# A change to a kernel

A Trainium2 kernel in raw Bass. Each change is traced through the code before it is run; then its result is given, and at the end why.

## The inputs

The reference program's inputs, by name, type and shape:

~~~text
L0_attn_x: float32 [8, 512, 128]
L0_attn_ln_g: float32 [128]
L0_attn_ln_b: float32 [128]
L0_attn_w_xproj: float32 [128, 192]
L0_attn_w_dt: float32 [64, 128]
L0_attn_b_dt: float32 [128]
L0_attn_A_log: float32 [128, 64]
L0_attn_D_ssm: float32 [128]
L0_attn_w_ssm_out: float32 [128, 128]
L0_attn_wq: float32 [128, 128]
L0_attn_wk: float32 [128, 32]
L0_attn_wv: float32 [128, 32]
L0_attn_wo: float32 [128, 128]
L0_attn_rel_bias: float32 [65, 16]
L0_attn_w_wm: float32 [128, 128]
L0_attn_b_wm: float32 [128]
L0_attn_episodic: float32 [1, 512, 16]
L0_attn_w_dc1: float32 [16, 64]
L0_attn_b_dc1: float32 [64]
L0_attn_w_dc2: float32 [64, 128]
L0_attn_b_dc2: float32 [128]
L0_attn_w_imp: float32 [128, 1]
L0_attn_b_imp: float32 [1]
L0_attn_w_conv: float32 [128, 4]
L0_attn_b_conv: float32 [128]
L0_ffn_kernel: float32 [128, 128]
L0_ffn_bias: float32 [128]
L0_ffn_a: float32 [128, 16]
L0_ffn_b: float32 [16, 128]
~~~

## The kernel

This version passes the check below. Parts that the changes do not touch are left out, as marked.

~~~python
from contextlib import ExitStack
import concourse.bass as bass
from concourse import mybir
F32 = mybir.dt.float32
BF16 = mybir.dt.bfloat16
ALU = mybir.AluOpType
ACT = mybir.ActivationFunctionType
AX = mybir.AxisListType
NB = 8
L = 512
D = 128
NT = L // 128
H, KVH, HD = 16, 4, 8
REP = H // KVH
W = 32
NBLK = L // W
# ... lines 17 to 24 left out
EPS = 1e-5
# ... lines 26 to 30 left out
RW_ATTN, RW_SSM, RW_CONV, RW_MEM, MEM_MIX = 0.2, 0.45, 0.15, 0.2, 0.3
ROUND = 12582912.0
RELPAD = 160
PRE = {n: i for i, n in enumerate(["xaT", "xnT", "dtpre", "v", "B", "C", "q", "k"])}
MEM = {n: i for i, n in enumerate(["es0", "pt0", "conv", "es1", "es2", "pt1", "es3", "pt2", "pt3"])}
TAIL = {n: i for i, n in enumerate(["proj", "back", "zT", "ffn"])}
N_PRE, N_MEM, N_TAIL = len(PRE), len(MEM), len(TAIL)
JOB_AT = {13: ("t", "back"), 15: ("p", "xaT"), 17: ("p", "xnT"), 19: ("p", "dtpre"), 21: ("p", "v"),
          23: ("t", "zT"), 26: ("t", "ffn"), 30: ("m", "es0"), 34: ("p", "B"), 35: ("p", "C"), 37: ("m", "pt0"),
          40: ("m", "conv"), 43: ("m", "es1"), 47: ("m", "es2"), 51: ("m", "pt1"), 53: ("m", "es3"),
          57: ("m", "pt2"), 59: ("m", "pt3"), 60: ("p", "q"), 62: ("p", "k")}
EMPTY_LAG = 0
LAST_PROJECT = {60: (0, 1), 61: (2, 3), 62: (4, 5)}
# ... lines 44 to 62 stand in the diff
    return SCORES_AT.get(s - lag)
def memory_tile_at(s, lag):
# ... lines 65 to 71 stand in the diff
POOL_Q = 3
def on_pool(s):
    return s % 4 == 3 or s % 8 == 5
def products(s, pool):
# ... lines 76 to 78 left out
UNIT_PAIRS = UNITS // 2
N_PARTS_DMA = 9
SP = {n: i + 1 for i, n in enumerate(
    ["abs", "relu", "exp", "sum", "less", "ln", "lost", "log1p", "dt", "u", "hi", "r", "mid", "lo"])}
# ... lines 83 to 89 stand in the diff
def hybrid_block_kernel(nc, x, ln_g, ln_b, w_xproj, w_dt, b_dt, A_log, D_ssm, w_ssm_out, wq, wk, wv,
                        wo, rel_bias, w_wm, b_wm, episodic, w_dc1, b_dc1, w_dc2, b_dc2, w_conv,
                        b_conv, ffn_w, ffn_bias, ffn_a, ffn_b, rel_dram, out):
    ctx = ExitStack()
    with ctx:
        def sb(name, shape, dt=F32):
            return ctx.enter_context(nc.sbuf_tensor(name, shape, dt))
        def sem(name):
            return ctx.enter_context(nc.semaphore(name))
        bank = [ctx.enter_context(nc.psum_tensor(f"bank{i}", [128, 512], F32)) for i in range(8)]
        uP, yP, sP, ptP, jobP = bank[0:4], bank[4], bank[5], bank[6], bank[7]
# ... lines 101 to 107 stand in the diff
        w_B2 = sb("w_B2", [D, 2, NS])
        w_C2 = sb("w_C2", [D, 2, NS])
        w_dt_s = sb("w_dt_s", [DTR, D])
        wq_s = sb("wq_s", [D, H * HD])
# ... lines 112 to 140 left out
        fa = sb("fa", [D, RANK])
        faT = sb("faT", [RANK, D])
        fb = sb("fb", [RANK, D])
        bias_row = sb("bias_row", [1, D])
# ... lines 145 to 153 stand in the diff
        xaT = [sb(f"xaT{p}", [D, LP]) for p in range(2)]
        xnT = sb("xnT", [D, L])
        B2 = [sb(f"B2_{p}", [128, L]) for p in range(2)]
        C2 = [sb(f"C2_{p}", [128, L]) for p in range(2)]
        sp_e, sp_r = (t[:, :, :].rearrange("p t d -> p (t d)") for t in (xn, xa))
# ... lines 159 to 173 left out
        q4 = sb("q4", [128, NBLK, REP, W])
        k4 = sb("k4", [128, KVH, LP])
        vw = sb("vw", [3 * W, NBLK, KVH, HD])
# ... lines 177 to 186 left out
        ao_q = sb("ao_q", [128, NBLK, KVH * HD])
# ... lines 188 to 197 left out
        fT = sb("fT", [D, L])
        x1 = sb("x1", [128, NT, D])
        outb = sb("outb", [128, NT, D])
        st2 = sb("st2", [128, NT, 6])
# ... lines 202 to 207 stand in the diff
        w_first, w_in = sem("w_first"), sem("w_in")
        a_in = sem("a_in")
        rel_out, bias_in = sem("rel_out"), sem("bias_in")
        bias_done = sem("bias_done")
        pool_zeros = sem("pool_zeros")
        w_scaled = sem("w_scaled")
        const_ready = sem("const_ready")
        pt_clean = sem("pt_clean")
        init = sem("init")
        u_ready = sem("u_ready")
        exp_done, dbx_done, scan_done = sem("exp_done"), sem("dbx_done"), sem("scan_done")
        prod_done, red_done, y_evac = sem("prod_done"), sem("red_done"), sem("y_evac")
        s_ready, s_max = sem("s_ready"), sem("s_max")
# ... lines 221 to 227 stand in the diff
        parts_in, v_in = sem("parts_in"), sem("v_in")
        rows_out = sem("rows_out")
        wide_in = [sem(f"wide_in{c}") for c in range(SLOTS)]
        urows_out, uodd_out, gbx_done = sem("urows_out"), sem("uodd_out"), sem("gbx_done")
        uwide_in = [sem(f"uwide_in{c}") for c in range(U_SLOTS)]
        uodd_in = [sem(f"uodd_in{c}") for c in range(2)]
        head_tables = sem("head_tables")
        delta_weight = sem("delta_weight")
        m_max, m_exp, m_inv, m_diag = sem("m_max"), sem("m_exp"), sem("m_inv"), sem("m_diag")
        out_ready, out_done = sem("out_ready"), sem("out_done")
        COUNT = {"p": N_PRE, "m": N_MEM, "t": N_TAIL}
        INDEX = {"p": PRE, "m": MEM, "t": TAIL}
        def wait(eng, s, value):
            if isinstance(value, int) and value <= 0:
                return
            eng.wait_ge(s, value)
# ... lines 244 to 264 left out
        def first(B):
            return isinstance(B, int) and B == 0
        def last(B):
            return isinstance(B, int) and B == NB - 1
        INIT = {n: i + 1 for i, n in enumerate(
# ... lines 270 to 273 left out
        N_FIRST_DMA, N_W_DMA, N_WO_DMA = 13, 14, 16
        def softplus_step(eng, B, name):
            steps = {"lost": (sp_t, sp_t, sp_e, ALU.subtract),
                     "log1p": (sp_l, sp_l, sp_t, ALU.subtract),
                     "dt": (dtv, sp_l, sp_r, ALU.add),
                     "u": (uv, dtv, xnT, ALU.mult)}
# ... lines 280 to 295 left out
        def _(sp):
            def x_load(B, tile, landed):
                src = x[B] if isinstance(B, int) else x[bass.ds(B, 1)].rearrange("a l d -> (a l) d")
                sp.dma_start(tile[:, :, :], src.rearrange("(t p) d -> p t d", p=128)).then_inc(landed, 16)
            x_load(0, x_sb, x_in)
            n = 0
            for dst, src in ((g_col, column(ln_g)), (b_col, column(ln_b)), (w_dti[:, :], w_xproj[:, 0:DTR]),
# ... lines 303 to 306 left out
                sp.dma_start(dst, src).then_inc(w_first, 16)
# ... lines 308 to 318 left out
            def widen_u(B, p, m):
# ... lines 320 to 323 left out
                for j in range(2):
                    row = p * 64 + 4 * m + j
                    src = bass.AP(flat.tensor, flat.offset + row * L, [[0, 64], [2 * L, 2], [1, L]])
                    sp.dma_start(uwide[m % U_SLOTS][64 * j:64 * j + 64, :, :], src).then_inc(uwide_in[m % U_SLOTS], 16)
            def widen_odd(B, p, m):
# ... lines 329 to 332 left out
                for j in range(2):
                    row = p * 64 + 32 + 8 * m + 2 + j
                    src = bass.AP(flat.tensor, flat.offset + row * L, [[0, 64], [4 * L, 2], [1, L]])
                    sp.dma_start(uodd[m % 2][64 * j:64 * j + 64, :, :], src).then_inc(uodd_in[m % 2], 16)
            def widen(B, p, m):
# ... lines 338 to 340 left out
                flat = dt_rows.rearrange("a d t -> (a d t)")
                for j in range(2):
                    row = p * D + 64 * (m % 2) + 2 * (m // 2) + j
# ... lines 344 to 351 stand in the diff
                    elif not last(B):
                        widen(B + 1, 1 - p, m + SLOTS - UNIT_PAIRS)
                    if m % 4 == 3:
                        if m // 4 + U_SLOTS < GROUPS // 2:
                            widen_u(B, p, m // 4 + U_SLOTS)
                        elif not last(B):
                            widen_u(B + 1, 1 - p, m // 4 + U_SLOTS - GROUPS // 2)
                    if m % 8 == 7:
                        if m // 8 + 2 < 4:
                            widen_odd(B, p, m // 8 + 2)
                        elif not last(B):
# ... lines 363 to 365 left out
                    if m == ROWS_AT["residual"]:
                        x_load(B, x1, xres_in)
                    if m in VALUE_DMA_AT and not first(B):
                        window_values(B, VALUE_DMA_AT[m])
                    if not last(B):
# ... lines 371 to 374 left out
            def load_weights():
                n = 0
                for dst, src in ((bconv_col, column(b_conv)), (bwm_col, column(b_wm)), (bdc2_col, column(b_dc2)),
# ... lines 378 to 383 left out
                    sp.dma_start(dst, src).then_inc(w_in, 16)
                    n += 1
                assert n == N_W_DMA
            def load_output_weights():
                sp.wait_ge(wo_clean, 1)
                for c in range(4):
# ... lines 390 to 396 stand in the diff
                    sp.wait_ge(const_ready, 3)
                else:
                    wait(sp, u_ready, B * N_VEC + 3)
                for j, m in (divmod(n, 4) for n in which):
                    blocks = [n for n in range(NBLK) if 0 <= n - 1 + j < NBLK and (n - 1 + j) % 4 == m]
# ... lines 402 to 409 left out
            def bias_back():
                sp.wait_ge(rel_out, 16)
                flat = rel_dram.rearrange("h q k -> (h q k)")
                for r in range(REP):
                    src = bass.AP(flat.tensor, flat.offset + r * W * RELPAD + W,
                                  [[RELPAD - 1, W], [REP * W * RELPAD, KVH], [1, 3 * W]])
                    sp.dma_start(bias3[r * W:(r + 1) * W, 1, :, :], src).then_inc(bias_in, 16)
            def front(B, p):
# ... lines 418 to 428 left out
                for at in VALUE_DMA_AT.values():
                    window_values(B, at)
                load_output_weights()
            def store(B, p):
                wait(sp, out_ready, B + 1)
                dst = out[B] if isinstance(B, int) else out[bass.ds(B, 1)].rearrange("a l d -> (a l) d")
# ... lines 435 to 438 left out
        def _(act):
            def decay_rates():
# ... lines 441 to 446 left out
                act.wait_ge(init, INIT["A_e"])
                nc.scalar.activation(A_rep[:, :], A_rep[:, :], ACT.Copy, scale=-1.0).then_inc(init, 1)
                nc.scalar.activation(relpad[:, W:W + 2 * W + 1], bank[3][0:H, 0:2 * W + 1], ACT.Copy,
# ... lines 450 to 456 stand in the diff
                    act.wait_ge(init, INIT["hid"])
                    nc.scalar.activation(hidT, jobP[0:64, :], ACT.Gelu, bias=bdc1_col[:, :]).then_inc(init, 1)
                if s == 2:
# ... lines 460 to 462 left out
                    nc.scalar.activation(decTs[:, :], decT, ACT.Copy, scale=float(D) ** -0.5).then_inc(init, 1)
                if s == 3:
                    act.wait_ge(init, INIT["dec_t"])
                    nc.scalar.activation(dec_m[:, :, :].rearrange("p c d -> p (c d)"), jobP[:, :], ACT.Copy,
                                         scale=RW_MEM * MEM_MIX).then_inc(init, 1)
                    nc.scalar.activation(wf_abs[:, :], wf[:, :], ACT.Abs).then_inc(init, 1)
                if s == 5:
                    act.wait_ge(init, INIT["w_bc"])
                    nc.scalar.activation(wsc[:, 0:1], jobP[:, 0:1], ACT.Copy).then_inc(init, 1)
                if s == 6:
# ... lines 473 to 479 stand in the diff
                ins.then_inc(ln_step, 1)
            def normalise2(B):
                wait(act, l2_step, B * N_L2 + L2["nb"])
                wait(act, out_done, B * 16 + 1)
                for t in range(NT):
                    ins = nc.scalar.activation(z[:, t, :], x1[:, t, :], ACT.Identity, bias=nbz[:, t:t + 1],
                                               scale=rz[:, t:t + 1])
                ins.then_inc(l2_step, 1)
# ... lines 488 to 494 stand in the diff
                    ins = nc.scalar.activation(q4[:, :, r, :], job[:, :].rearrange("p (n q) -> p n q", q=W), ACT.Copy,
                                               scale=q_mask[:, r:r + 1])
                return ins
            def key_copies(half, job):
                for g in (2 * half, 2 * half + 1):
                    ins = nc.scalar.activation(k4[32 * g:32 * g + 32, g, HALO:HALO + L], job[32 * g:32 * g + 32, :],
                                               ACT.Copy)
# ... lines 502 to 505 left out
            def pre_job(name, B, p, front=False):
# ... lines 507 to 511 left out
                if name == "xaT":
                    ins = nc.scalar.activation(xaT[p][:, HALO:HALO + L], job[:, :], ACT.Copy)
                elif name == "xnT":
                    ins = nc.scalar.activation(xnT[:, :], job[:, :], ACT.Identity, bias=b_col, scale=g_col)
                elif name in "BC":
                    ins = nc.scalar.activation((B2 if name == "B" else C2)[p][:, :], job[:, :], ACT.Copy)
# ... lines 518 to 526 left out
                elif name == "v":
                    wait(act, v_in, B * 16 * N_V_DMA)
                    ins = nc.scalar.activation(v_tok[:, :, :, :].rearrange("p t g h -> p (t g) h"),
                                               job[:, 0:128].rearrange("p (a h) -> p a h", h=HD), ACT.Copy)
# ... lines 531 to 534 left out
            def softplus_exp(B):
                wait(act, sp_step, B * N_SP + SP["relu"])
                nc.scalar.activation(sp_e[:, :], sp_e[:, :], ACT.Exp, scale=-1.0).then_inc(sp_step, 1)
# ... lines 538 to 540 left out
                nc.scalar.activation(sp_t[:, :], sp_t[:, :], ACT.Copy, bias=-1.0).then_inc(sp_step, 1)
# ... lines 542 to 544 left out
            def high_parts(B):
                wait(act, parts_in, B * 16 * N_PARTS_DMA)
                wait(act, sp_step, B * N_SP + SP["u"])
                nc.scalar.activation(parts[:, 0, :], uv[:, :], ACT.Copy).then_inc(sp_step, 1)
            def mid_parts(B):
                wait(act, sp_step, B * N_SP + SP["r"])
                nc.scalar.activation(parts[:, 1, :], res[:, :], ACT.Copy).then_inc(sp_step, 1)
            def front(B, p):
                ln_apply(B)
                scale_xn(B)
                act.wait_ge(const_ready, 1)
                for name in PRE:
                    if name == "dtpre":
                        decay_rates()
                    if name == "B":
                        softplus_exp(B)
# ... lines 561 to 572 left out
            def unit_exp(B, s):
# ... lines 574 to 580 left out
                nc.scalar.activation(to, wide[m % SLOTS][:, s % 2, :], ACT.Exp,
                                     scale=A_rep[:, g:g + 1]).then_inc(exp_done, 1)
            def y_copy(B):
                wait(act, red_done, (B + 1) * GROUPS)
                nc.scalar.activation(yT[:, :], yP[:, :], ACT.Copy).then_inc(y_evac, 1)
            def probabilities(B, k, half):
                if half == 0:
                    wait(act, s_max, B * NBLK + k + 1)
                    wait(act, pt_ready, B * NBLK + k - 1)
                    wait(act, p_inv, B * NBLK + k - 3)
                for g in (2 * half, 2 * half + 1):
                    ins = nc.scalar.activation(prob[:, k % 2, g, :], s_sb[:, k % 2, g, :], ACT.Exp,
                                               bias=nmax[:, k % 2, g:g + 1], scale=-1.0,
# ... lines 594 to 596 left out
            def probT_copy(B, k):
                wait(act, pt_ready, B * NBLK + k + 1)
                wait(act, pv_ready, B * NBLK + k)
                nc.scalar.activation(probT[:, :, :].rearrange("p g t -> p (g t)"), ptP[0:3 * W, :], ACT.Copy) \
                    .then_inc(pt_evac, 1)
            def raw_copy(B, k):
                wait(act, pv_ready, B * NBLK + k + 1)
                wait(act, turned, B * NBLK + k - 1)
                nc.scalar.activation(ao_raw[:, k % 2, :], ptP[:, 0:128], ACT.Copy).then_inc(raw_evac, 1)
            def heads_copy(B):
                wait(act, heads_ready, B + 2)
                nc.scalar.activation(aoT[:, :, :, :].rearrange("p c r q -> p (c r q)"), ptP[:, :], ACT.Copy,
                                     scale=RW_ATTN).then_inc(heads_evac, 1)
# ... lines 610 to 618 left out
            def mem_diag(B, t):
                wait(act, m_inv, B * NT + t + 1)
                nc.scalar.activation(mdiag[:, t % 2, :], ident[:, :], ACT.Copy, scale=minv[:, t:t + 1]).then_inc(m_diag, 1)
            def memT_copy(B, t):
# ... lines 623 to 625 left out
                nc.scalar.activation(mprobT[:, :, t * 128:(t + 1) * 128],
                                     jobP[:, :].rearrange("p (c t) -> p c t", c=4), ACT.Copy).then_inc(done["m"], 1)
# ... lines 628 to 632 left out
            def conv_tanh(B):
                nc.scalar.activation(cv_a[:, :], cv_v[:, :], ACT.Tanh, scale=0.5).then_inc(cv_step, 1)
# ... lines 635 to 637 left out
            def zT_copy(B):
                wait_job(act, "t", B, "zT")
                nc.scalar.activation(zT[:, :], jobP[:, :], ACT.Copy).then_inc(done["t"], 1)
            def empty_job(fam, name, B, p):
                if fam == "p":
                    if not last(B):
                        pre_job(name, B + 1, 1 - p)
                elif name == "zT":
                    if not first(B):
                        zT_copy(B - 1)
                elif name == "conv":
# ... lines 649 to 655 stand in the diff
                    elif not last(B):
                        unit_exp(B + 1, s + AHEAD - UNITS)
                    if first(B):
                        setup_step(s - SETUP_AT)
                    else:
                        if s == 0:
                            heads_copy(B - 1)
                        if s == AT["y_copy"]:
                            y_copy(B - 1)
                        if s == AT["proj_copy"]:
                            proj_copy(B - 1)
                        if s == AT["normalise2"]:
                            normalise2(B - 1)
                    for half in range(2):
                        k = block_at(s, EXP_LAG[half])
                        if k is not None:
                            probabilities(B, k, half)
                    k = block_at(s, PT_COPY_LAG)
                    if k is not None:
                        probT_copy(B, k)
                    k = block_at(s, RAW_COPY_LAG)
                    if k is not None:
                        raw_copy(B, k)
                    t = memory_tile_at(s, M_EXP_LAG)
                    if t is not None:
                        mem_exp(B, t)
                    t = memory_tile_at(s, M_DIAG_LAG)
                    if t is not None:
# ... lines 684 to 687 left out
                    if fam == "p" and name in "qk" and not last(B):
                        second_half(name, B + 1)
                    if s == AT["tanh"]:
                        conv_tanh(B)
                    if not last(B):
                        if s == AT["ln_apply"]:
                            ln_apply(B + 1)
                        if s == AT["scale_xn"]:
                            scale_xn(B + 1)
                        if s == AT["softplus_exp"]:
                            softplus_exp(B + 1)
                        if s == AT["softplus_logs"]:
                            softplus_logs(B + 1)
                        if s == AT["high"]:
                            high_parts(B + 1)
                        if s == AT["mid"]:
                            mid_parts(B + 1)
            def tail(B, p):
# ... lines 706 to 708 left out
                normalise2(B)
# ... lines 710 to 712 left out
        def _(pe):
            mm = nc.tensor.matmul
            def transposes(srcs, rows, step, job=jobP):
                for c, src in enumerate(srcs):
                    ins = nc.tensor.transpose(job[0:rows, c * step:(c + 1) * step], src, ident[:, :])
# ... lines 718 to 720 left out
            pe.wait_ge(a_in, 16 * 3)
            nc.tensor.transpose(bank[2][:, 0:D], alog2[:, :, :].rearrange("p j n -> p (j n)"), ident[:, :]).then_inc(init, 1)
            nc.tensor.transpose(bank[3][0:H, 0:2 * W + 1], rel_raw[:, :], ident[0:2 * W + 1, 0:2 * W + 1]).then_inc(init, 1)
            pe.wait_ge(w_first, 16 * N_FIRST_DMA)
# ... lines 725 to 731 stand in the diff
                    pe.wait_ge(init, INIT["epi_c"])
                    mm(jobP[0:64, :], w_dc1_s[:, :], epiT, start=True, stop=True).then_inc(init, 1)
                if s == 2:
                    pe.wait_ge(init, INIT["gelu"])
# ... lines 736 to 747 left out
                    nc.tensor.transpose(jobP[0:RANK, 0:D], fa[:, :], ident[:, :]).then_inc(init, 1)
                if s == 7:
                    pe.wait_ge(init, INIT["fa_c"])
                    mm(jobP[:, 0:D], faT[:, :], fb[:, :], start=True, stop=True).then_inc(init, 1)
# ... lines 752 to 757 stand in the diff
                    f, b, n = before[0]
                    wait(pe, done[f], job_count(f, b, n))
            def filled(ins, fam, B, name):
                ins.then_inc(ready[fam], 1)
                before[0] = (fam, B, name)
            def pre_job(name, B, p, front=False):
# ... lines 764 to 768 left out
                if name == "xaT":
                    wait(pe, ln_step, B * N_LN + LN["xa"])
                    ins = transposes([xa[:, t, :] for t in range(NT)], 128, 128, job)
                elif name == "xnT":
                    wait(pe, ln_step, B * N_LN + LN["xn"])
                    ins = transposes([xn[:, t, :] for t in range(NT)], 128, 128, job)
# ... lines 775 to 821 left out
            def scores(B, p, k):
                if k == 0:
                    wait(pe, done["p"], job_count("p", B, "k"))
                wait(pe, s_max, B * NBLK + k)
                wait(pe, ao_norm, B * NBLK + max(0, k - TURN_AHEAD))
                mm(sP[:, 0:KVH * 3 * W], q4[:, k, :, :].rearrange("p r q -> p (r q)"), k4[:, :, k * W:k * W + 3 * W],
                   start=True, stop=True).then_inc(s_ready, 1)
            def prob_transposes(B, k):
                wait(pe, p_exp, B * NBLK + k + 1)
                wait(pe, raw_evac, B * NBLK + k)
# ... lines 832 to 836 left out
            def values(B, p, k):
                if k == 0:
                    wait(pe, v_in, (B + 1) * 16 * N_V_DMA)
                wait(pe, pt_evac, B * NBLK + k + 1)
                for g in range(KVH):
                    ins = mm(ptP[32 * g:32 * g + HD, 0:128], vw[:, k, g, :], probT[:, g, :], start=True, stop=True)
                ins.then_inc(pv_ready, 1)
# ... lines 844 to 849 stand in the diff
                transposes([ao_q[:, 4 * a:4 * a + 4, :].rearrange("p k c -> p (k c)") for a in range(4)], 128, 128, ptP) \
                    .then_inc(heads_ready, 1)
            def conv_tap(B, p, tap):
# ... lines 853 to 897 left out
            def ffn_begin(B):
                fill("t", B, "ffn")
# ... lines 900 to 902 left out
            def tail_job(name, B, p):
                if name != "ffn":
# ... lines 905 to 908 left out
                elif name == "zT":
                    wait(pe, l2_step, B * N_L2 + L2["z"])
# ... lines 911 to 914 left out
            def body(B, p):
                before[0] = ("p", B, "k")
                for s in range(UNITS):
                    if s + AHEAD < UNITS:
                        unit_u(B, p, s + AHEAD)
                    elif not last(B):
# ... lines 921 to 923 left out
                    else:
                        if s == AT["reduce"]:
                            reduce_group(B - 1, GROUPS - 1)
                        if 0 <= s - AT["project"] < N_PROJ:
                            project(B - 1, 1 - p, s - AT["project"])
                    if s >= AT["reduce"] + 4 and (s - AT["reduce"]) % 4 == 0:
                        reduce_group(B, (s - AT["reduce"]) // 4 - 1)
# ... lines 931 to 945 stand in the diff
                        if s == JOB_SLOT["conv"] - 1 + tap // 2:
                            conv_tap(B, p, tap)
                    fam, name = JOB_AT.get(s, ("", ""))
                    if s == AT["ffn"] and not first(B):
# ... lines 950 to 952 left out
                    if fam == "p" and not last(B):
# ... lines 954 to 956 left out
                    if last(B):
                        for n in LAST_PROJECT.get(s, ()):
                            project(B, p, n)
            def tail(B, p):
# ... lines 961 to 967 left out
                tail_job("ffn", B, p)
            run_batches(pe, front, body, tail)
        @block.vector
        def _(dve):
            v = nc.vector
            dve.sem_inc(out_done, 1)
            def first_tables():
# ... lines 975 to 977 left out
                v.tensor_scalar(w_dtiT[:, :], bank[0][0:DTR, 0:D], 1.0, None, ALU.mult).then_inc(delta_weight, 1)
                v.tensor_reduce(q_mask[:, :], ident[:, :].rearrange("p (g r h) -> p r g h", g=KVH, r=REP), AX.XY,
                                ALU.add).then_inc(head_tables, 1)
                v.tensor_scalar(wk_rep[:, :].rearrange("p (g r h) -> p g r h", g=KVH, r=REP),
                                wk_s[:, :].rearrange("p (g h) -> p g h", g=KVH).unsqueeze(2)
                                .to_broadcast([D, KVH, REP, HD]), 1.0, None, ALU.mult).then_inc(head_tables, 1)
                dve.wait_ge(head_tables, 1)
                v.tensor_scalar(q_mask[:, :], q_mask[:, :], -float(HD) ** -0.5, None, ALU.mult).then_inc(head_tables, 1)
                dve.wait_ge(delta_weight, 3)
                v.tensor_scalar(w_delta[:, :], bank[1][:, 0:D], 1.0, None, ALU.mult).then_inc(delta_weight, 1)
            def finish_bias():
                dve.wait_ge(bias_in, 16 * REP)
                for row in (0, 2):
                    v.tensor_scalar(bias3[:, row, :, W * (row == 0):3 * W - W * (row == 2)],
                                    bias3[:, 1, :, W * (row == 0):3 * W - W * (row == 2)], 1.0, None, ALU.mult)
                v.memset(bias3[:, 0, :, 0:W], -MASKED)
# ... lines 994 to 1000 stand in the diff
                    v.tensor_scalar(bwm_s[:, :], bwm_col, RW_MEM, None, ALU.mult)
                    for k in range(TAPS):
                        ins = v.tensor_scalar(convdiag[:, k, :], ident[:, :], wconv_s[:, k:k + 1], None, ALU.mult)
                    ins.then_inc(w_scaled, 1)
                    dve.wait_ge(w_scaled, 2)
                    v.scalar_tensor_tensor(w_x[:, :], w_ssm[:, :], dssm_col, w_x[:, :], ALU.mult, ALU.add).then_inc(w_scaled, 1)
# ... lines 1007 to 1012 left out
                if s == 5:
                    dve.wait_ge(init, INIT["w_c"])
                    v.reciprocal(wsc[:, 3:4], wsc[:, 0:1]).then_inc(init, 1)
                    dve.wait_ge(init, INIT["w_r"])
                    v.tensor_scalar(wsc[:, 1:2], wsc[:, 3:4], 7.0, None, ALU.mult)
                    v.tensor_scalar(wsc[:, 2:3], wsc[:, 0:1], 1.0 / 7.0, None, ALU.mult).then_inc(init, 1)
                    dve.wait_ge(init, INIT["w_s"])
                    v.tensor_scalar(wf_abs[:, :], wf[:, :], wsc[:, 1:2], ROUND, ALU.mult, ALU.add).then_inc(init, 1)
# ... lines 1021 to 1023 left out
                    v.tensor_scalar(wf_abs[:, :], wf_abs[:, :], -8.0, wsc[:, 2:3], ALU.max, ALU.mult).then_inc(init, 1)
                if s == 7:
                    dve.wait_ge(init, INIT["ab"])
                    v.tensor_tensor(W2[:, :], wf_abs[:, :], jobP[:, 0:D], ALU.add).then_inc(init, 1)
            def ln_stats(B):
                wait(dve, x_in, B * 16 + 16)
                for t in range(NT):
                    ins = v.bn_stats(st[:, t, :], x_sb[:, t, :])
                ins.then_inc(ln_step, 1)
            def ln_stats_there(B):
                dve.wait_ge(ln_step, B * N_LN + LN["stats"])
            def ln_aggr(B):
# ... lines 1036 to 1064 stand in the diff
                part_step(v, B, "r")
                part_step(v, B, "lo")
            def unit_input(B, p, s):
                if s == 0:
# ... lines 1069 to 1073 left out
                v.tensor_tensor(uP[s % 4][:, :], uP[s % 4][:, :], B2[p][:, :], ALU.mult).then_inc(dbx_done, 1)
            def unit_scan(B, s):
# ... lines 1076 to 1082 left out
                    kept, into = decay[:, q, :], uP[q]
                wait(dve, prod_done, B * PAIRS + s // 2 - 3)
                v.tensor_tensor_scan(hst[:, s % 8, :], kept, into[:, :], 0.0, ALU.mult,
                                     ALU.add).then_inc(scan_done, 1)
# ... lines 1087 to 1094 stand in the diff
                    ins = v.tensor_tensor_reduce(s_sb[:, k % 2, g, :], sP[:, g * 3 * W:(g + 1) * 3 * W],
                                                 bias3[:, row, g, :], 1.0, BIG, ALU.add, ALU.min,
                                                 nmax[:, k % 2, g:g + 1])
                ins.then_inc(s_max, 1)
            def inverse_sums(B, k):
                wait(dve, p_exp, B * NBLK + k + 1)
                v.reciprocal(pinv[:, k % 4, :], psum_r[:, k % 4, :]).then_inc(p_inv, 1)
            def output_norm(B, k):
                wait(dve, turned, B * NBLK + k + 1)
                wait(dve, p_inv, B * NBLK + k + 1)
                wait(dve, heads_ready, B)
                v.tensor_tensor(ao_q[:, k, :].rearrange("p (g h) -> p g h", h=HD),
                                sP[:, KVH * 3 * W:].rearrange("p (g c) -> p g c", c=W)[:, :, 0:HD],
                                pinv[:, k % 4, :].unsqueeze(2).to_broadcast([128, KVH, HD]), ALU.mult).then_inc(ao_norm, 1)
# ... lines 1109 to 1111 left out
            def mem_inv(B, t):
                wait(dve, m_exp, B * NT + t + 1)
                v.reciprocal(minv[:, t:t + 1], msum[:, t:t + 1]).then_inc(m_inv, 1)
            def conv_gate(B):
                wait(dve, cv_step, B * N_CV + CV["tanh"])
                wait(dve, ready["t"], B * N_TAIL - N_TAIL + 1)
                v.scalar_tensor_tensor(cv_a[:, :], jobP[:, :], bconv_col, cv_a[:, :], ALU.add, ALU.mult).then_inc(cv_step, 1)
                wait(dve, cv_step, B * N_CV + CV["cs"])
                dve.sem_inc(done["m"], 1)
            def residual(B):
                wait_job(dve, "t", B, "back")
                wait(dve, xres_in, B * 16 + 16)
                v.tensor_tensor(x1[:, :, :], jobP[:, :].rearrange("p (t d) -> p t d", t=NT), x1[:, :, :], ALU.add) \
                    .then_inc(l2_step, 1)
                dve.wait_ge(l2_step, B * N_L2 + L2["x1"])
                dve.sem_inc(done["t"], 1)
                for t in range(NT):
                    ins = v.bn_stats(st2[:, t, :], x1[:, t, :])
                ins.then_inc(l2_step, 1)
            def stats2_there(B):
                dve.wait_ge(l2_step, B * N_L2 + L2["stats"])
            def aggr2(B):
# ... lines 1134 to 1145 stand in the diff
                    .then_inc(out_ready, 1)
                dve.wait_ge(out_ready, B + 1)
                dve.sem_inc(done["t"], 1)
            def body(B, p):
                for s in range(UNITS):
                    if s == AT["ln_aggr"] and not last(B):
                        ln_stats_there(B + 1)
                    k = block_at(s, BIAS_LAG)
                    if k is not None:
                        scores_there(B, k)
                    if s == AT["aggr2"] and not first(B):
# ... lines 1157 to 1166 left out
                    k = block_at(s, BIAS_LAG)
                    if k is not None:
                        bias_and_max(B, k)
                    k = block_at(s, INV_LAG)
                    if k is not None:
                        inverse_sums(B, k)
                    k = block_at(s, NORM_LAG)
                    if k is not None:
                        output_norm(B, k)
                    t = memory_tile_at(s, M_MAX_LAG)
                    if t is not None:
                        mem_max(B, t)
                    t = memory_tile_at(s, M_INV_LAG)
                    if t is not None:
                        mem_inv(B, t)
                    if s == AT["gate"]:
                        conv_gate(B)
                    if not first(B):
                        if s == AT["residual"]:
# ... lines 1186 to 1194 stand in the diff
                        if s == AT["ln_stats"]:
# ... lines 1196 to 1218 stand in the diff
            g.affine_select(out=ident[:, :], in_=ident[:, :], compare_op=ALU.not_equal, fill=1.0, base=0,
                            pattern=[[-1, 128]], channel_multiplier=1).then_inc(const_ready, 1)
            def other_constants():
                g.memset(k4[:, :, :], 0.0).then_inc(const_ready, 1)
# ... lines 1223 to 1229 left out
                turn = 2
                pool.wait_ge(pool_zeros, turn)
                for part in range(3):
# ... lines 1233 to 1236 left out
                    turn += 1
                    pool.wait_ge(pool_zeros, turn)
                for j in range(2):
                    rows = sel_red[64 * j:64 * j + 64, :, :]
                    ins = g.affine_select(out=rows, in_=rows, compare_op=ALU.not_equal, fill=1.0, base=-j,
                                          pattern=[[-2, GROUPS], [1, 32]], channel_multiplier=0)
                    if j == 0:
                        ins.then_inc(pool_zeros, 1)
# ... lines 1245 to 1255 stand in the diff
            def pair_product(B, p, m):
                wait(pool, scan_done, B * UNITS + 2 * m + 2)
                if m % 2 == 0:
                    wait(pool, red_done, B * GROUPS + m // 2 - 1)
                g.tensor_tensor(prod[:, 2 * (m % 4):2 * (m % 4) + 2, :], hst[:, 2 * (m % 4):2 * (m % 4) + 2, :],
                                C2[p][:, :].unsqueeze(1).to_broadcast([128, 2, L]), ALU.mult).then_inc(prod_done, 1)
            def pool_input(B, p, s):
                i, q = divmod(s, 4)
                if s == 3:
                    wait(pool, done["p"], job_count("p", B, "B"))
                if q == POOL_Q and i % 2 == 0:
                    wait(pool, uwide_in[(i // 2) % U_SLOTS], (B * (GROUPS // 2 // U_SLOTS) + i // 2 // U_SLOTS + 1) * 32)
                if q != POOL_Q and i % 4 == 1:
# ... lines 1269 to 1276 stand in the diff
                        pair_product(B, p, s // 2)
                    for ahead in (4, 5, 6):
                        t = s + ahead
                        if s % 2 == 1 and (t == s + 6 and t % 4 == 3 or t == s + 4 and t % 8 == 5):
                            if t < UNITS:
                                pool_input(B, p, t)
                            elif not last(B):
                                pool_input(B + 1, 1 - p, t - UNITS)
                    if not first(B):
# ... lines 1286 to 1293 stand in the diff
                        for name in ("r", "lo"):
                            if s == AT[name]:
                                part_step(g, B + 1, name)
# ... lines 1297 to 1320 left out
~~~

## The check

Each version is built for the chip and then run in the instruction-level simulator with its race detector on. The run must end, and the outputs must be finite and agree with the reference within bounds. A version can fail by a data race, a semaphore race, a deadlock, NaN or inf, wrong values, a read of memory that it has not written, or a refusal by the build. The simulator fills memory that was never written with NaN and refuses most reads of bytes that still belong to an earlier tile.

## Change 1, to the kernel above

~~~diff
--- before.py
+++ after.py
@@ -44,19 +44,19 @@
 JOB_SLOT = {name: s for s, (_, name) in JOB_AT.items()}
 AT = {
     "reduce": 3, "y_copy": 5, "project": 1, "proj_copy": 12, "residual": 14, "aggr2": 16, "root2": 17,
-    "shift2": 20, "normalise2": 21, "ffn": 25, "output": 29,
-    "ln_stats": 1, "ln_aggr": 3, "ln_vars": 4, "ln_root": 7, "ln_shift": 10, "ln_apply": 12, "scale_xn": 13, "softplus_exp": 20,
+    "normalise2": 20, "ffn": 25, "output": 29,
+    "ln_stats": 3, "ln_aggr": 4, "ln_root": 5, "ln_apply": 13, "scale_xn": 14, "softplus_exp": 20,
     "softplus_logs": 21, "lost": 22, "log1p": 23, "dt": 24, "u": 25, "high": 28, "r": 30,
     "mid": 33, "lo": 35,
     "tanh": 40, "gate": 42,
 }
 SETUP_AT = 5
 ROWS_AT = {"store": 15, "residual": 21, "rows": 14}
-VALUE_DMA_AT = {3: (0, 1, 2, 3, 4, 5), 4: (6, 7, 8), 5: (9, 10, 11)}
+VALUE_DMA_AT = {1: (0, 1, 2, 3, 4, 5), 2: (6, 7, 8), 3: (9, 10, 11)}
 PART_DMA_AT = {16: 0, 18: 1, 20: 2}
 M_MAX_LAG, M_EXP_LAG, M_INV_LAG, M_DIAG_LAG = 2, 3, 4, 5
 SCORES_AT = {6 + 3 * k: k for k in range(NBLK)}
-BIAS_LAG, EXP_LAG, INV_LAG, PT_LAG, PT_COPY_LAG, PV_LAG, RAW_COPY_LAG, TURN_LAG, NORM_LAG = 2, (3, 4), 8, 6, 6, 8, 8, 10, 11
+BIAS_LAG, EXP_LAG, INV_LAG, PT_LAG, PT_COPY_LAG, PV_LAG, RAW_COPY_LAG, TURN_LAG, NORM_LAG = 2, (3, 4), 8, 6, 6, 8, 8, 9, 10
 TURN_AHEAD = 3
 AHEAD = 2
 def block_at(s, lag):
@@ -65,7 +65,7 @@
     fam, name = JOB_AT.get(s - lag, ("", ""))
     return int(name[2]) if name[:2] == "es" else None
 LN = {n: i + 1 for i, n in enumerate(
-    ["stats", "aggr", "t", "inv", "ratio", "s", "r", "nb", "xa", "xn"])}
+    ["stats", "aggr", "ve", "nm", "r", "nb", "vr", "vrr", "ve2", "r2", "xa", "xn"])}
 N_LN = len(LN)
 SLOTS = 4
 U_SLOTS = 2
@@ -83,7 +83,7 @@
 N_SP = len(SP)
 CV = {n: i + 1 for i, n in enumerate(["v", "tanh", "cs"])}
 N_CV = len(CV)
-L2 = {n: i + 1 for i, n in enumerate(["x1", "stats", "aggr", "t", "r", "nb", "z"])}
+L2 = {n: i + 1 for i, n in enumerate(["x1", "stats", "aggr", "ve", "nm", "r", "nb", "z"])}
 N_L2 = len(L2)
 N_PROJ = 3 + 4 + REP
 N_V_DMA = 12
@@ -101,7 +101,9 @@
         ident = sb("ident", [128, 128])
         sel_bc = sb("sel_bc", [96, GROUPS, 2, NS], BF16)
         sel_red = sb("sel_red", [128, GROUPS, 32])
-        mhalf = sb("mhalf", [128, 2 * NT])
+        mhalf = sb("mhalf", [128, NT])
+        mone = sb("mone", [128, NT])
+        eps_t = sb("eps_t", [128, NT])
         w_dti = sb("w_dti", [D, DTR])
         w_dtiT = sb("w_dtiT", [DTR, D])
         w_delta = sb("w_delta", [D, D])
@@ -145,9 +147,11 @@
         x_sb = sb("x_sb", [128, NT, D])
         st = sb("st", [128, NT, 6])
         mv = sb("mv", [128, NT, 2])
-        vv = sb("vv", [128, 2 * NT])
-        vi = sb("vi", [128, NT])
-        rr = sb("rr", [128, 2 * NT])
+        ve = sb("ve", [128, NT])
+        rr = sb("rr", [128, NT])
+        vr = sb("vr", [128, NT])
+        rr2 = sb("rr2", [128, NT])
+        nm = sb("nm", [128, NT])
         nb = sb("nb", [128, NT])
         xa = sb("xa", [128, NT, D])
         xn = sb("xn", [128, NT, D])
@@ -202,6 +206,7 @@
         mv2 = sb("mv2", [128, NT, 2])
         vz = sb("vz", [128, NT])
         rz = sb("rz", [128, NT])
+        nmz = sb("nmz", [128, NT])
         nbz = sb("nbz", [128, NT])
         zT, z = fT, outb
         x_in, xres_in = sem("x_in"), sem("xres_in")
@@ -221,7 +226,7 @@
         p_exp, p_inv = sem("p_exp"), sem("p_inv")
         pt_ready, pt_evac, pv_ready, raw_evac = sem("pt_ready"), sem("pt_evac"), sem("pv_ready"), sem("raw_evac")
         turned, ao_norm, heads_ready, heads_evac = sem("turned"), sem("ao_norm"), sem("heads_ready"), sem("heads_evac")
-        wo_clean = sem("wo_clean")
+        wo_clean, wo_in = sem("wo_clean"), sem("wo_in")
         ready = {f: sem(f"{f}_job_ready") for f in "pmt"}
         done = {f: sem(f"{f}_job_done") for f in "pmt"}
         ln_step, sp_step, cv_step, l2_step = sem("ln_step"), sem("sp_step"), sem("cv_step"), sem("l2_step")
@@ -344,8 +349,6 @@
                     src = bass.AP(flat.tensor, flat.offset + row * L, [[0, 64], [32 * L, 2], [1, L]])
                     sp.dma_start(wide[m % SLOTS][64 * j:64 * j + 64, :, :], src).then_inc(wide_in[m % SLOTS], 16)
             def body(B, p):
-                if not last(B):
-                    x_load(B + 1, x_sb, x_in)
                 for m in range(UNIT_PAIRS):
                     if m + SLOTS < UNIT_PAIRS:
                         widen(B, p, m + SLOTS)
@@ -390,7 +393,7 @@
                     for g in range(KVH):
                         sp.dma_start(wo4[32 * c + g * HD:32 * c + g * HD + HD, c, :, :],
                                      wo[g * REP * HD:(g + 1) * REP * HD, :].rearrange("(r h) e -> h r e", r=REP)) \
-                            .then_inc(w_in, 16)
+                            .then_inc(wo_in, 16)
             def window_values(B, which):
                 wait(sp, done["p"], job_count("p", B, "v"))
                 if first(B):
@@ -450,7 +453,7 @@
                                      scale=-1.0).then_inc(init, 1)
             def setup_step(s):
                 if s == 0:
-                    act.wait_ge(w_in, 16 * (N_W_DMA + N_WO_DMA))
+                    act.wait_ge(w_in, 16 * N_W_DMA)
                     act.wait_ge(init, INIT["epi_t"])
                     nc.scalar.activation(epiT, jobP[0:CD, :], ACT.Copy).then_inc(init, 1)
                 if s == 1:
@@ -473,7 +476,7 @@
                     act.wait_ge(init, INIT["fa_t"])
                     nc.scalar.activation(faT[:, :], jobP[0:RANK, 0:D], ACT.Copy).then_inc(init, 1)
             def ln_apply(B):
-                wait(act, ln_step, B * N_LN + LN["nb"])
+                wait(act, ln_step, B * N_LN + LN["r2"])
                 for t in range(NT):
                     ins = nc.scalar.activation(xa[:, t, :], x_sb[:, t, :], ACT.Identity, bias=nb[:, t:t + 1],
                                                scale=rr[:, t:t + 1])
@@ -488,7 +491,7 @@
             def scale_xn(B):
                 wait(act, ln_step, B * N_LN + LN["xa"])
                 for t in range(NT):
-                    ins = nc.scalar.activation(xn[:, t, :], xa[:, t, :], ACT.Copy, scale=rr[:, NT + t:NT + t + 1])
+                    ins = nc.scalar.activation(xn[:, t, :], xa[:, t, :], ACT.Copy, scale=rr2[:, t:t + 1])
                 ins.then_inc(ln_step, 1)
             def query_copies(half, job):
                 for r in (2 * half, 2 * half + 1):
@@ -649,7 +652,12 @@
                     conv_bias(B)
                 elif name[:2] == "pt":
                     memT_copy(B, int(name[2]))
+            def x_load(B):
+                src = x[B] if isinstance(B, int) else x[bass.ds(B, 1)].rearrange("a l d -> (a l) d")
+                act.dma_start(x_sb[:, :, :], src.rearrange("(t p) d -> p t d", p=128)).then_inc(x_in, 16)
             def body(B, p):
+                if not last(B):
+                    x_load(B + 1)
                 for s in range(UNITS):
                     if s + AHEAD < UNITS:
                         unit_exp(B, s + AHEAD)
@@ -725,7 +733,7 @@
             nc.tensor.transpose(bank[0][0:DTR, 0:D], w_dti[:, :], ident[:, :]).then_inc(delta_weight, 1)
             def setup_step(s):
                 if s == 0:
-                    pe.wait_ge(w_in, 16 * (N_W_DMA + N_WO_DMA))
+                    pe.wait_ge(w_in, 16 * N_W_DMA)
                     wait(pe, done["p"], job_count("p", 0, "v"))
                     transposes([epi[:, c, :] for c in range(4)], CD, 128).then_inc(init, 1)
                 if s == 1:
@@ -752,6 +760,7 @@
                 if s == 8:
                     pe.wait_ge(init, INIT["W2"])
                     pe.wait_ge(w_scaled, 4)
+                    pe.wait_ge(wo_in, 16 * N_WO_DMA)
             before = [None]
             def fill(fam, B, name):
                 if before[0] is not None:
@@ -844,6 +853,8 @@
             def turn(B, k):
                 wait(pe, raw_evac, B * NBLK + k + 1)
                 wait(pe, ao_norm, B * NBLK + k)
+                if k + TURN_AHEAD >= NBLK:
+                    wait(pe, s_max, (B + 1) * NBLK)
                 nc.tensor.transpose(sP[:, KVH * 3 * W:], ao_raw[:, k % 2, :], ident[:, :]).then_inc(turned, 1)
             def heads(B):
                 wait(pe, ao_norm, (B + 1) * NBLK)
@@ -931,15 +942,15 @@
                     k = block_at(s, 0)
                     if k is not None:
                         scores(B, p, k)
+                    k = block_at(s, TURN_LAG)
+                    if k is not None:
+                        turn(B, k)
                     k = block_at(s, PT_LAG)
                     if k is not None:
                         prob_transposes(B, k)
                     k = block_at(s, PV_LAG)
                     if k is not None:
                         values(B, p, k)
-                    k = block_at(s, TURN_LAG)
-                    if k is not None:
-                        turn(B, k)
                     if s == UNITS - 1:
                         heads(B)
                     for tap in range(TAPS):
@@ -994,7 +1005,7 @@
                 v.memset(bias3[:, 2, :, 2 * W:3 * W], -MASKED).then_inc(bias_done, 1)
             def setup_step(s):
                 if s == 1:
-                    dve.wait_ge(w_in, 16 * (N_W_DMA + N_WO_DMA))
+                    dve.wait_ge(w_in, 16 * N_W_DMA)
                     v.tensor_scalar(w_ssm[:, :], w_ssm[:, :], RW_SSM, None, ALU.mult).then_inc(w_scaled, 1)
                     v.scalar_tensor_tensor(w_x[:, :], w_x[:, :], RW_MEM, ident[:, :], ALU.mult, ALU.add).then_inc(w_scaled, 1)
                     v.tensor_scalar(cs_id[:, :], ident[:, :], 0.5 * RW_CONV, None, ALU.mult)
@@ -1036,29 +1047,12 @@
                 for t in range(NT):
                     ins = v.bn_aggr(mv[:, t, :], st[:, t, :])
                 ins.then_inc(ln_step, 1)
-            def ln_vars(B, n):
-                wait(dve, ln_step, B * N_LN + LN["aggr"] + n)
-                if n == 0:
-                    ins = v.tensor_scalar(vv[:, 0:NT], mv[:, :, 1], EPS, None, ALU.add)
-                if n == 1:
-                    ins = v.reciprocal(vi[:, :], vv[:, 0:NT])
-                if n == 2:
-                    ins = v.tensor_tensor(vi[:, :], mv[:, :, 1], vi[:, :], ALU.mult)
-                if n == 3:
-                    ins = v.tensor_scalar(vv[:, NT:2 * NT], vi[:, :], EPS, None, ALU.add)
-                ins.then_inc(ln_step, 1)
-            def ln_shift(B):
-                wait(dve, ln_step, B * N_LN + LN["r"])
-                v.scalar_tensor_tensor(nb[:, :], mv[:, :, 0], -1.0, rr[:, 0:NT], ALU.mult, ALU.mult).then_inc(ln_step, 1)
             def front(B, p):
                 v.memset(wo4[:, :, :, :], 0.0).then_inc(wo_clean, 1)
                 v.memset(ptP[:, :], 0.0).then_inc(pt_clean, 1)
                 ln_stats(B)
                 ln_stats_there(B)
                 ln_aggr(B)
-                for n in range(4):
-                    ln_vars(B, n)
-                ln_shift(B)
                 first_tables()
                 for name in ("lost", "log1p", "dt", "u"):
                     softplus_step(v, B, name)
@@ -1087,8 +1081,6 @@
             def scores_there(B, k):
                 wait(dve, s_ready, B * NBLK + k + 1)
                 wait(dve, p_exp, B * NBLK + k - 1)
-                if k >= TURN_AHEAD:
-                    wait(dve, turned, B * NBLK + k - TURN_AHEAD + 1)
             def bias_and_max(B, k):
                 row = 0 if k == 0 else 2 if k == NBLK - 1 else 1
                 for g in range(KVH):
@@ -1134,12 +1126,6 @@
                 for t in range(NT):
                     ins = v.bn_aggr(mv2[:, t, :], st2[:, t, :])
                 ins.then_inc(l2_step, 1)
-            def vars2(B):
-                wait(dve, l2_step, B * N_L2 + L2["aggr"])
-                v.tensor_scalar(vz[:, :], mv2[:, :, 1], EPS, None, ALU.add).then_inc(l2_step, 1)
-            def shift2(B):
-                wait(dve, l2_step, B * N_L2 + L2["r"])
-                v.scalar_tensor_tensor(nbz[:, :], mv2[:, :, 0], -1.0, rz[:, :], ALU.mult, ALU.mult).then_inc(l2_step, 1)
             def output(B):
                 wait_job(dve, "t", B, "ffn")
                 v.tensor_tensor(outb[:, :, :], jobP[:, :].rearrange("p (t d) -> p t d", t=NT), x1[:, :, :], ALU.add) \
@@ -1186,9 +1172,6 @@
                             residual(B - 1)
                         if s == AT["aggr2"]:
                             aggr2(B - 1)
-                            vars2(B - 1)
-                        if s == AT["shift2"]:
-                            shift2(B - 1)
                         if s == AT["output"]:
                             output(B - 1)
                     if not last(B):
@@ -1196,23 +1179,19 @@
                             ln_stats(B + 1)
                         if s == AT["ln_aggr"]:
                             ln_aggr(B + 1)
-                        if 0 <= s - AT["ln_vars"] < 4:
-                            ln_vars(B + 1, s - AT["ln_vars"])
-                        if s == AT["ln_shift"]:
-                            ln_shift(B + 1)
                 unit_scan(B, UNITS - 1)
             def tail(B, p):
                 residual(B)
                 stats2_there(B)
                 aggr2(B)
-                vars2(B)
-                shift2(B)
                 output(B)
             run_batches(dve, front, body, tail)
         @block.gpsimd
         def _(pool):
             g = nc.gpsimd
+            g.memset(eps_t[:, :], EPS)
             g.memset(mhalf[:, :], -0.5)
+            g.memset(mone[:, :], -1.0)
             g.memset(relpad[:, :], -MASKED)
             g.memset(ident[:, :], 0.0).then_inc(pool_zeros, 1)
             pool.wait_ge(pool_zeros, 1)
@@ -1245,11 +1224,16 @@
                         turn += 1
                         pool.wait_ge(pool_zeros, turn)
                 ins.then_inc(const_ready, 1)
-            def ln_roots(B):
-                wait(pool, ln_step, B * N_LN + LN["s"])
-                g.tensor_tensor(rr[:, :], vv[:, :], mhalf[:, :], ALU.pow).then_inc(ln_step, 1)
+            def ln_root_step(B, n):
+                o, a, b, op = ((ve, mv[:, :, 1], eps_t, ALU.add), (nm, mv[:, :, 0], mone, ALU.mult),
+                               (rr, ve[:, :], mhalf, ALU.pow), (nb, nm[:, :], rr, ALU.mult),
+                               (vr, mv[:, :, 1], rr, ALU.mult), (vr, vr[:, :], rr, ALU.mult),
+                               (vr, vr[:, :], eps_t, ALU.add), (rr2, vr[:, :], mhalf, ALU.pow))[n]
+                wait(pool, ln_step, B * N_LN + LN["aggr"] + n)
+                g.tensor_tensor(o[:, :], a, b[:, :], op).then_inc(ln_step, 1)
             def front(B, p):
-                ln_roots(B)
+                for n in range(8):
+                    ln_root_step(B, n)
                 other_constants()
                 pool.wait_ge(const_ready, 3)
                 pool_input(B, p, 3)
@@ -1269,8 +1253,10 @@
                     wait(pool, uodd_in[(i // 4) % 2], (B * 2 + i // 8 + 1) * 32)
                 g.tensor_tensor(pool_slot(s), pool_slot(s), B2[p][:, :], ALU.mult).then_inc(gbx_done, 1)
             def root2(B):
-                wait(pool, l2_step, B * N_L2 + L2["t"])
-                g.tensor_tensor(rz[:, :], vz[:, :], mhalf[:, 0:NT], ALU.pow).then_inc(l2_step, 1)
+                for n, (o, a, b, op) in enumerate(((vz, mv2[:, :, 1], eps_t, ALU.add), (nmz, mv2[:, :, 0], mone, ALU.mult),
+                                                   (rz, vz[:, :], mhalf, ALU.pow), (nbz, nmz[:, :], rz, ALU.mult))):
+                    wait(pool, l2_step, B * N_L2 + L2["aggr"] + n)
+                    g.tensor_tensor(o[:, :], a, b[:, :], op).then_inc(l2_step, 1)
             def body(B, p):
                 for s in range(UNITS):
                     if s % 2 == 1:
@@ -1286,8 +1272,9 @@
                         if s == AT["root2"]:
                             root2(B - 1)
                     if not last(B):
-                        if s == AT["ln_root"]:
-                            ln_roots(B + 1)
+                        if 0 <= s - AT["ln_root"] < 4:
+                            ln_root_step(B + 1, 2 * (s - AT["ln_root"]))
+                            ln_root_step(B + 1, 2 * (s - AT["ln_root"]) + 1)
                         for name in ("lost", "log1p", "dt", "u"):
                             if s == AT[name]:
                                 softplus_step(g, B + 1, name)
~~~

### Trace

1. Hunks in order.
- `AT`, `VALUE_DMA_AT`: new slots; `TURN_LAG` 10→9, `NORM_LAG` 11→10.
- `LN`: 12 steps on `ln_step`; `L2`: 8 steps on `l2_step`.
- New tiles `mone`, `eps_t`, `ve`, `vr`, `rr2`, `nm`, `nmz`; `mhalf` and `rr` become [128, 4]; new semaphore `wo_in`.
- SP `body`: `x_load(B + 1, x_sb, x_in)` removed; the `wo4` DMAs count on `wo_in`.
- ACT: the `w_in` wait drops to 224; `ln_apply` waits for `r2`; `scale_xn` reads `rr2`; new `x_load` into `x_sb` on `x_in`.
- PE: the `w_in` wait drops to 224; a `wo_in` wait at setup step 8; `turn` (bank 5, `sP`) gains an `s_max` wait and moves directly behind `scores`.
- DVE: `w_in` wait 224; `ln_vars`, `ln_shift`, `vars2`, `shift2` removed; the `turned` wait in `scores_there` removed.
- Pool: memsets of `eps_t`, `mone`; `ln_root_step` (8 ops); `root2` (4 ops).

2. Counting `ln_step`. Increments per batch: stats 1, aggr 1, Pool 8, `xa` 1, `xn` 1, total 12 = `N_LN`. Pool step n waits for `LN["aggr"] + n` = 2+n and raises the count to 3+n; n=7 gives 10 = `LN["r2"]`, which `ln_apply` waits for. Each Pool op waits for the completion of the one before it, so `ve`→`rr`→`nb` and the in-place `vr` chain are ordered. Values: `vr` = var·rr·rr = var/(var+eps), then +eps, then power −0.5: the same quantity as the old `vi` path. `nb` = −mean·rr. In `body`, s=5..8 issue n=0..7 once each.

3. Counting `l2_step`. x1, stats, aggr, four Pool ops, z: 8 = `N_L2`. `root2` waits for 3, 4, 5, 6 and leaves 7 = `L2["nb"]`, the wait of `normalise2`. Slots are 16 (aggr2), 17 (root2), 20 (normalise2), so no cycle arises.

4. New constants and operands. `eps_t`, `mhalf`, `mone` are memset first on Pool, followed by `g.memset(ident[:, :], 0.0).then_inc(pool_zeros, 1)` and `pool.wait_ge(pool_zeros, 1)`. The Trainium skill, GPSIMD Engine Reference, states that core k serves its own 16 partitions of each instruction in turn; writer and reader cover the same partitions and the wait lies between them. All operands of the new Pool steps are fp32 SBUF, none is PSUM; `mv[:, :, 1]` is a strided [128, 4] read. `ve`, `nm`, `vr`, `rr2`, `nmz` are each written by a Pool step before any read.

5. The `w_in` split. 14 DMAs × 16 = 224 is now the whole count of `w_in`, so the waits meet only the full total. `wo_in` reaches 16 × 16 = 256; PE waits for it at s = 5+8 = 13 of batch 0. The reader of `wo4` is presumably `project`, whose lines are left out; its first printed call, `project(B - 1, ...)`, is in batch 1, after that wait.

6. `x_load` on ACT. Can the DMA overwrite `x_sb` while batch B still reads it? Readers are `ln_stats(B)` and `ln_apply(B)`. ACT's earlier `scale_xn(B)` executed `wait(act, ln_step, B * N_LN + LN["xa"])`, which needs `ln_apply(B)` complete, and that follows stats through the chain. For B=0 this is in `front`, for B≥1 at s=14 of the previous body. `ln_stats(B+1)` waits for `x_in` ≥ 16(B+1)+16 with one DMA in flight. The `xa` wait in `scale_xn` closes the hazard.

7. `VALUE_DMA_AT` 1, 2, 3. `window_values` keeps `wait(sp, done["p"], ...)` and `wait(sp, u_ready, B * N_VEC + 3)`. What `u_ready` counts is in lines left out, so the overwrite of `vw` cannot be judged.

8. Bank 5, the schedule. `sP` columns 0:384 hold scores, 384:512 the turned output, both on 128 partitions. Slots for block k: `scores` 6+3k, `bias_and_max` 8+3k, `turn` now 15+3k, `output_norm` 16+3k. So `turn(k)` shares slot 15+3k with `scores(k+3)` and follows it on PE; `bias_and_max(k+3)` is at 17+3k. Before the change `turn(k)` was at 16+3k and `output_norm(k)` at 17+3k, behind `bias_and_max(k+3)` in the DVE body; the removed line `wait(dve, turned, B * NBLK + k - TURN_AHEAD + 1)` held `bias_and_max(k+3)` until `turn(k)` completed.

9. Does the removal leave `turn(k)` unordered against `bias_and_max(k+3)`? For B=0, k=0: DVE slot 16 runs `output_norm(0, 0)` with `wait(dve, turned, 1)`; DVE slot 17 runs `bias_and_max(0, 3)`. The wait stands earlier in the DVE stream, so the read starts after the transpose completes. The other direction: `scores(0, 3)` waits for `s_max` ≥ 3, so `bias_and_max(0..2)` are complete before it, and `turn(0)` comes after that wait in the PE stream. Middle, k=6: slot 33, `scores(9)` waits for `s_max` ≥ 9; `output_norm(6)` at 34 waits for `turned` ≥ 7; `bias_and_max(9)` at 35. Both directions hold. k=12: slot 51 with `scores(15)`, `s_max` ≥ 15, norm at 52, bias at 53.

10. The last three blocks. k=13 (slot 54) has no `scores` ahead of it; 13+3 ≥ 16 triggers `wait(pe, s_max, (B + 1) * NBLK)`, met by `bias_and_max(15)` at DVE slot 53. k=14 and 15 (slots 57, 60) likewise. That DVE op needs `s_ready` from slot 51 and `p_exp` of block 13, both earlier, so the new wait cannot hang.

11. `output_norm(k)` reading bank 5 against PE writes. It waits for `turned` ≥ k+1. Did `scores(k+3)` finish too? The Trainium skill, TensorE: Matmul & The Clock Gate, states that matmuls start and end in program order and that a transpose is a matmul, so `turned` implies it. Later writes: `scores(k+4)` waits for `ao_norm` ≥ k+4−3 = k+1, and `turn(k+1)` waits for `ao_norm` ≥ k+1, both meaning `output_norm(k)` is complete. Across batches `scores(B+1, 0)` waits for `ao_norm` ≥ 16(B+1). No engine pair meets in the bank.

12. Deadlock on the earlier `turn`. It waits for `raw_evac` ≥ k+1: `raw_copy(k)` at ACT slot 14+3k needs `values(k)` at PE slot 14+3k and `turned` ≥ k−1, both earlier. `output_norm(k)` needs `p_inv` ≥ k+1 from DVE slot 14+3k. `prob_transposes(k+1)` at 15+3k needs the same `raw_evac` count. `ao_raw[:, k % 2]` is guarded by the unchanged `turned` wait.

13. Cross-batch reuse. Pool reads `mv` until n=4; `ln_aggr` of the next batch rewrites it. `rr2` is read by `scale_xn` and rewritten a batch later. The chain is one counter: `ln_stats(B+1)` needs `x_in`, issued by ACT behind the `xa` wait, which covers `mv`, `rr`, `nb`. For `rr2`, DVE's waits on `p_exp` from later ACT work precede the next stats. `ln_stats(B+1)` increments after `xn(B)` by the same route. With `ln_stats` at 3 and `ln_stats_there` at the top of slot 4, the order of count and wait is kept.

14. Weighing. No fault was followed to a failure. The riskiest new access is the `turn` transpose into `sP[:, KVH * 3 * W:]` beside `bias_and_max(k+3)`; it is closed by `wait(dve, turned, B * NBLK + k + 1)` in `output_norm` one slot earlier, and for the last blocks by the new `s_max` wait. The residual risks are the earlier `vw` DMAs, decided by omitted lines, and the reliance on matmul order in step 11. The version is expected to pass.

Verdict before the run: it passes the check (chance of passing: 70 in 100).

### Result

The version passed the check. It also gave the right result on a Trainium2 chip.

## Why change 1 passed

A near version failed with a data race:

~~~text
PsumBankConflict: PSUM bank conflict (core 0): PE WRITE(bank5) and the earlier DVE READ(bank5) both use PSUM bank 5, partitions 0-31, and nothing orders them: the earlier instruction is DVE instruction #298 and engine PE is only synchronized with DVE instructions through #291.
[cut]
~~~

From that version to this one:

~~~diff
--- before.py
+++ after.py
@@ -854,4 +854,6 @@
                 wait(pe, raw_evac, B * NBLK + k + 1)
                 wait(pe, ao_norm, B * NBLK + k)
+                if k + TURN_AHEAD >= NBLK:
+                    wait(pe, s_max, (B + 1) * NBLK)
                 nc.tensor.transpose(sP[:, KVH * 3 * W:], ao_raw[:, k % 2, :], ident[:, :]).then_inc(turned, 1)
             def heads(B):
~~~

The place most likely to break is PSUM bank 5, `sP`, where `turn` writes `sP[:, KVH * 3 * W:]` and `bias_and_max` reads columns 0:384 on the same partitions. The Trainium skill, PSUM — Partial Sum Buffer, states that two engines must be kept apart per bank and quadrant, even at different columns.

With `TURN_LAG` 9, `turn(k)` follows `scores(k+3)` in slot 15+3k. The wait `wait(pe, s_max, B * NBLK + k)` in `scores` then covers every earlier `bias_and_max`, but only for k up to 12.

`turn(13)` in slot 54 has no `scores` before it. Its own waits (`ao_norm` 13, `raw_evac` 14) do not reach `bias_and_max(15)` in DVE slot 53. The added `wait(pe, s_max, (B + 1) * NBLK)` under `k + TURN_AHEAD >= NBLK` orders that pair.

The near version lacks those two lines. Its message reports a PE write to bank 5 with no order against an earlier DVE read, and the message names neither instruction. The only pair that the two lines order is `turn(13)` against `bias_and_max(15)`: `turn(14)` and `turn(15)` already wait for `ao_norm` 14 and 15, raised in DVE slots 55 and 58, behind slot 53. The same skill page says such a collision raises an error on trn2; no chip run of the near version is shown.

The opposite direction is held by `wait(dve, turned, B * NBLK + k + 1)` in `output_norm`, one slot before `bias_and_max(k+3)`.

The trace in hindsight. The forecast was right. Step 10 decided it: blocks 13 to 15 have no `scores` ahead of `turn`, and the new `s_max` wait covers them. Step 9 closed the removed `turned` wait. Step 13 is false for the first batch: in batch 0 no DVE wait on `p_exp` with a count above 0 comes before slot 14, so none precedes `ln_stats(1)` in slot 3. Step 5 guessed the reader of `wo4` ("presumably `project`"), step 7 left the `vw` overwrite to omitted lines, and step 10 took the emission of `s_ready` and `p_exp` from printed slots only. The pass settles the earlier `vw` DMAs and the step 11 reliance on matmul order for the simulator's race detector. The chip run gave the right result.

To carry over. When a PE write into a PSUM bank shared with a DVE reader is ordered only by a wait in a neighbouring PE instruction, run the last trips by hand: where that neighbour is no longer issued, something else must order the write after the read, such as its own wait or another wait ahead of it on PE.
